# A change to a kernel

A Trainium2 kernel in raw Bass. Each change is traced through the code before it is run; then its result is given, and at the end why.

## The inputs

The reference program's inputs, by name, type and shape:

~~~text
x: float32 [128, 128, 256]
adj: float32 [128, 128]
L0_gnn_Wq: float32 [256, 256]
L0_gnn_bq: float32 [256]
L0_gnn_Wk: float32 [256, 256]
L0_gnn_bk: float32 [256]
L0_gnn_Wv: float32 [256, 256]
L0_gnn_bv: float32 [256]
L0_gnn_Wo: float32 [256, 256]
L0_gnn_bo: float32 [256]
L0_ffn_Wg: float32 [256, 8]
L0_ffn_bg: float32 [8]
L0_ffn_W1: float32 [8, 256, 384]
L0_ffn_b1: float32 [8, 384]
L0_ffn_W2: float32 [8, 384, 256]
L0_ffn_b2: float32 [8, 256]
~~~

## The kernel

This version passes the check below. Parts that the changes do not touch are left out, as marked.

~~~python
from contextlib import ExitStack
import concourse.bass as bass
from concourse import mybir
F32 = mybir.dt.float32
F32R = mybir.dt.float32r
BF16 = mybir.dt.bfloat16
I32 = mybir.dt.int32
U32 = mybir.dt.uint32
ALU = mybir.AluOpType
ACT = mybir.ActivationFunctionType
AX = mybir.AxisListType
P = 128
# ... lines 13 to 20 left out
def build(nc, x, adj, Wq, bq, Wk, bk, Wv, bv, Wo, bo, Wg, bg, W1, b1, W2, b2, out, x1_dram, rows_dram, expert_dram):
    GRAPHS, N, D = x.shape
    EXPERTS, _, HID = W1.shape
    TOKENS = GRAPHS * N
    KB = D // P
# ... lines 26 to 34 left out
    with ctx:
# ... lines 36 to 38 left out
        w2 = keep("w2", [P, 2, EXPERTS, HB * D], F32R)
        ident = keep("ident", [P, P], F32)
        slots = keep("slots", [P, TOP_K, GRAPHS], F32)
        outputs_at = keep("outputs_at", [P, TOP_K, GRAPHS], I32)
        top_scores = keep("top_scores", [P, TOP_K, GRAPHS], F32)
        counts = keep("counts", [P, EXPERTS], F32)
        count_rows = keep("count_rows", [P, EXPERTS], F32)
        setup_weights(nc, W1, W2, w1, w2, ident, EXPERTS, D, HID)
        attention(nc, x_rows, adj, Wq, bq, Wk, bk, Wv, bv, Wo, bo, Wg, bg, ident, slots, top_scores,
                  counts, count_rows, x1_dram, rows_dram, GRAPHS, D, EXPERTS, CAP)
        experts(nc, b1, b2, w1, w2, ident, counts, count_rows, slots, outputs_at, rows_dram, expert_dram, EXPERTS, D, HID, CAP,
                TILES, TOKENS * TOP_K // P)
        combine(nc, outputs_at, top_scores, x1_dram, expert_dram, out_rows, GRAPHS, D)
def setup_weights(nc, W1, W2, w1, w2, ident, EXPERTS, D, HID):
    KB, HB = D // P, HID // P
    with ExitStack() as ctx:
# ... lines 55 to 65 left out
        def _(sp):
            for n, (src, _, blocks, _) in enumerate(pieces):
                if n >= RING:
                    sp.wait_ge(split_low, n - RING + 1)
                sp.dma_start(raw[:, n % RING, :].rearrange("p (k h) -> p k h", k=blocks), src).then_inc(
# ... lines 71 to 77 left out
        def _(dve):
            for n, (_, dst, _, e) in enumerate(pieces):
                dve.wait_ge(split_high, n + 1)
                dve.tensor_tensor(dst[:, LOW, e, :], raw[:, n % RING, :], dst[:, HIGH, e, :],
                                  ALU.subtract).then_inc(split_low, 1)
# ... lines 83 to 85 left out
            pool.wait_ge(ident_zero, 1)
            pool.affine_select(out=ident[:], in_=ident[:], compare_op=ALU.not_equal, fill=1.0, base=0,
                               pattern=[[-1, P]], channel_multiplier=1).then_inc(ident_done, 1)
def attention(nc, x_rows, adj, Wq, bq, Wk, bk, Wv, bv, Wo, bo, Wg, bg, ident, slots, top_scores,
              counts, count_rows, x1_dram, rows_dram, GRAPHS, D, EXPERTS, CAP):
    KB, RG, HH = D // P, P // HEAD_DIM, HEADS * HEAD_DIM // P
    VW = HEAD_DIM + 1
# ... lines 93 to 101 stand in the diff
    with ExitStack() as ctx:
        def sb(name, shape, dt=F32):
            return ctx.enter_context(nc.sbuf_tensor(name, shape, dt))
        def pb(name, shape):
            return ctx.enter_context(nc.psum_tensor(name, shape, F32))
        def sem(name):
            return ctx.enter_context(nc.semaphore(name))
        raw = sb("attn_raw", [P, 4, KB * D])
        wall = sb("attn_w", [P, 2, 4, KB, D], F32R)
        wg = sb("wg", [P, KB, EXPERTS])
        bqk = sb("bqk", [P, 2, KB])
        bv_all = sb("bv_all", [P, D])
        bo_all = sb("bo_all", [P, D])
        bg_all = sb("bg_all", [P, EXPERTS])
        mask = sb("mask", [P, P])
# ... lines 117 to 127 stand in the diff
        v1 = sb("v1", [P, 4, HEADS, VW])
        scores = sb("scores", [P, 2, HEADS, P])
        row_max = sb("row_max", [P, 2, HEADS])
        neg_max = sb("neg_max", [P, 2, HEADS])
        probsT = sb("probsT", [P, HEADS, P])
        denom = sb("denom", [P, 2, HEADS])
# ... lines 134 to 144 stand in the diff
        top8 = sb("top8", [P, 4, 8])
        top8_at = sb("top8_at", [P, 4, 8], U32)
        top_at = sb("top_at", [P, 2, 2, TOP_K])
        chosen = sb("chosen", [P, 2, TOP_K, 2, EXPERTS])
        either = sb("either", [P, 2, 2, EXPERTS], BF16)
        place = sb("place", [P, 2, 2, EXPERTS])
        picked = sb("picked", [P, 2, TOP_K, 2, EXPERTS])
        slot_f = sb("slot_f", [P, 2, TOP_K, 2])
        slot_i = sb("slot_i", [P, 4, TOP_K, 2], I32)
        ps_s = pb("ps_s", [P, RG, 512])
        ps_qk = pb("ps_qk", [P, KB, 2 * P])
        ps_vo = pb("ps_vo", [P, 2, D])
        ps_t = pb("ps_t", [P, 512])[:, 0:KB * P]
        ps_o = pb("ps_o", [P, 512])
        o_ps = ps_o[:, 0:HEADS * VW].rearrange("p (h c) -> p h c", c=VW)
# ... lines 160 to 180 stand in the diff
        def run(eng, step):
            for t in range(HEAD_STEPS):
                step(t // UNROLL, t % UNROLL, lambda lag: t >= lag)
            with eng.Fori(HEAD_STEPS // UNROLL, GRAPHS // UNROLL) as base:
                for u in range(UNROLL):
                    step(base, u, lambda lag: True)
            for t in range(GRAPHS, GRAPHS + L_LAST):
                step(t // UNROLL, t % UNROLL, lambda lag: t - lag < GRAPHS)
        def graph(base, u, lag):
            return base * UNROLL + (u - lag)
        def turns(base, u, lag, ring):
# ... lines 192 to 197 stand in the diff
        @block.sync
        def _(sp):
            for k, w in enumerate((Wq, Wk, Wv, Wo)):
                sp.dma_start(raw[:, k, :].rearrange("p (k d) -> p k d", k=KB),
                             w.rearrange("(k p) d -> p k d", p=P)).then_inc(const_loaded, 16)
            sp.dma_start(mask[:], adj).then_inc(const_loaded, 16)
            sp.dma_start(wg[:], Wg.rearrange("(k p) e -> p k e", p=P)).then_inc(const_loaded, 16)
            for k, b in enumerate((bq, bk)):
                for blk in range(KB):
                    sp.dma_start(bqk[:, k, blk:blk + 1], b[blk * P:(blk + 1) * P].unsqueeze(1)).then_inc(
                        const_loaded, 16)
            for dst, b in ((bv_all, bv), (bo_all, bo), (bg_all, bg)):
# ... lines 210 to 218 stand in the diff
                    if old(base, u, L_S, 4):
# ... lines 220 to 231 stand in the diff
                if live(L_S):
                    i, par, cols = graph(base, u, L_S), (u - L_S) // 2 % 2, (u - L_S) % 2 * P
                    pe.wait_ge(qk_low, i + (2 if (u - L_S) % 2 == 0 else 1))
                    if live(L_PV + 1) and old(base, u, L_PV + 1, 0):
                        pe.wait_ge(pT_act, graph(base, u, L_PV + 1) + 1)
                        pe.wait_ge(pT_dve, graph(base, u, L_PV + 1) + 1)
                    if old(base, u, L_S, 1):
                        pe.wait_ge(max_done, i)
                    for hh in range(HH):
                        for n, (a, b) in enumerate(PASSES):
                            for r in range(RG):
                                rows = slice(r * HEAD_DIM, (r + 1) * HEAD_DIM)
# ... lines 244 to 248 left out
                if live(L_XT):
                    i = graph(base, u, L_XT)
                    pe.wait_ge(normed, i + 1)
                    if old(base, u, L_XT, 1):
                        pe.wait_ge(xT_low, i)
                    if live(L_OT + 1) and old(base, u, L_OT + 1, 0):
                        pe.wait_ge(oT_low, graph(base, u, L_OT + 1) + 1)
                    if live(L_GT + 1) and old(base, u, L_GT + 1, 0):
                        pe.wait_ge(gT_done, graph(base, u, L_GT + 1) + 1)
                    for kb in range(KB):
                        mm = pe.transpose(ps_t[:, kb * P:(kb + 1) * P], xn[:, (u - L_XT) % 2, kb * P:(kb + 1) * P],
                                          ident[:])
                    mm.then_inc(xT_mm, 1)
                if live(L_QK):
                    i, which, par = graph(base, u, L_QK), (u - L_QK) % 2, (u - L_QK) // 2 % 2
                    pe.wait_ge(xT_low, i + (2 if which == 0 else 1))
                    if old(base, u, L_QK, 1):
# ... lines 266 to 271 left out
                if live(L_V):
                    i, par, cols = graph(base, u, L_V), (u - L_V) // 2 % 2, (u - L_V) % 2 * P
                    pe.wait_ge(xT_low, i + 1)
                    if old(base, u, L_V, 1):
                        pe.wait_ge(v_done, i)
                    if live(L_X1 + 1) and old(base, u, L_X1 + 1, 0):
                        pe.wait_ge(x1_done, graph(base, u, L_X1 + 1) + 1)
                    for n, (kb, (a, b)) in enumerate((kb, ab) for kb in range(KB) for ab in PASSES):
                        mm = pe.matmul(ps_vo[:, 0, :], xT[a][:, par, kb, cols:cols + P], wall[:, b, 2, kb, :],
                                       start=n == 0, stop=n == 3 * KB - 1)
                    mm.then_inc(v_mm, 1)
                if live(L_PV):
                    i, buf = graph(base, u, L_PV), (u - L_PV) % 2
                    pe.wait_ge(exp_done, i + 1)
                    if live(L_S):
                        pe.wait_ge(max_done, graph(base, u, L_S) + 1)
                    elif old(base, u, L_PV, 1):
# ... lines 289 to 294 left out
                if live(L_TOP):
                    i, buf = graph(base, u, L_TOP), (u - L_TOP) % 2
                    pe.wait_ge(gT_done, i + 1)
                    if old(base, u, L_TOP, 1):
                        pe.wait_ge(logits_done, i)
                    if live(L_PV + 1):
                        pe.wait_ge(o_done, graph(base, u, L_PV + 1) + 1)
                    else:
                        pe.wait_ge(placed, graph(base, u, L_RANK) // 2 * 2)
# ... lines 304 to 306 left out
                if live(L_RANK) and (u - L_RANK) % 2 == 1:
                    pair, pp = pair_of(base, u, L_RANK), (u - L_RANK) // 2 % 2
                    pe.wait_ge(either_done, pair + 1)
                    if not live(L_TOP):
                        pe.wait_ge(logits_done, graph(base, u, L_RANK) + 1)
                        pe.wait_ge(placed, 2 * pair)
# ... lines 313 to 316 left out
                    pe.matmul(total_ps, ones[:], either[:, pp, 1, :], start=False, stop=True).then_inc(rank_mm, 1)
                if live(L_OT):
                    i, buf = graph(base, u, L_OT), (u - L_OT) % 2
                    pe.wait_ge(o_done, i + 1)
                    if old(base, u, L_OT, 1):
                        pe.wait_ge(oT_low, i)
                    if live(L_XT):
                        pe.wait_ge(xT_low, graph(base, u, L_XT) + 1)
                    if live(L_GT + 1) and old(base, u, L_GT + 1, 0):
                        pe.wait_ge(gT_done, graph(base, u, L_GT + 1) + 1)
# ... lines 327 to 329 left out
                if live(L_X1):
                    i, buf = graph(base, u, L_X1), (u - L_X1) % 2
                    pe.wait_ge(oT_low, i + 1)
                    if old(base, u, L_X1, 1):
                        pe.wait_ge(x1_done, i)
                    if live(L_V):
                        pe.wait_ge(v_done, graph(base, u, L_V) + 1)
                    for n, (kb, (a, b)) in enumerate((kb, ab) for kb in range(KB) for ab in PASSES):
                        mm = pe.matmul(ps_vo[:, 1, :], oT[a][:, buf, kb, :], wall[:, b, 3, kb, :],
                                       start=n == 0, stop=n == 3 * KB - 1)
                    mm.then_inc(proj_mm, 1)
                if live(L_PV):
                    i = graph(base, u, L_PV)
                    pe.wait_ge(v_done, i + 1)
                    if old(base, u, L_PV, 1):
                        pe.wait_ge(o_done, i)
                    if live(L_TOP) and old(base, u, L_TOP, 0):
                        pe.wait_ge(logits_done, graph(base, u, L_TOP) + 1)
                    if live(L_RANK) and (u - L_RANK) % 2 == 1:
                        pe.wait_ge(placed, 2 * pair_of(base, u, L_RANK) + 2)
                    pe.wait_ge(pT_act, i + 1)
                    pe.wait_ge(pT_dve, i + 1)
                    for h in range(HEADS):
                        mm = pe.matmul(o_ps[:, h, :], probsT[:, h, :], v1[:, (u - L_PV) % 4, h, :],
                                       start=True, stop=True)
                    mm.then_inc(pv_mm, 1)
                if live(L_GT):
                    i = graph(base, u, L_GT)
                    pe.wait_ge(normed2, i + 1)
                    if live(L_OT):
                        pe.wait_ge(oT_low, graph(base, u, L_OT) + 1)
                    if old(base, u, L_GT, 1):
                        pe.wait_ge(gT_done, i)
                    for kb in range(KB):
                        mm = pe.transpose(ps_t[:, kb * P:(kb + 1) * P],
                                          xn2[:, (u - L_GT) % 8, kb * P:(kb + 1) * P], ident[:])
# ... lines 366 to 370 left out
        def _(act):
# ... lines 372 to 378 left out
            def step(base, u, live):
                if live(L_PV):
                    i = graph(base, u, L_PV)
                    if old(base, u, L_PV, 1):
# ... lines 383 to 385 left out
                if live(L_QK):
                    i, which, par = graph(base, u, L_QK), (u - L_QK) % 2, (u - L_QK) // 2 % 2
                    if old(base, u, L_QK, 4):
# ... lines 389 to 393 left out
                if live(L_XT):
                    i, par, cols = graph(base, u, L_XT), (u - L_XT) // 2 % 2, (u - L_XT) % 2 * P
                    if old(base, u, L_XT, 4):
                        act.wait_ge(v_mm, i - 2)
                        act.wait_ge(qk_mm, i - 2 - (u - L_XT) % 2)
                    act.wait_ge(xT_mm, i + 1)
                    act.activation(xT[HIGH][:, par, :, cols:cols + P],
                                   ps_t[:].rearrange("p (k n) -> p k n", k=KB), ACT.Copy).then_inc(xT_high, 1)
                if live(L_S):
                    i, buf = graph(base, u, L_S), (u - L_S) % 2
# ... lines 404 to 408 left out
                if live(L_OT):
                    i, buf = graph(base, u, L_OT), (u - L_OT) % 2
                    if old(base, u, L_OT, 2):
# ... lines 412 to 415 left out
                if live(L_GT):
                    i, buf = graph(base, u, L_GT), (u - L_GT) % 2
                    if old(base, u, L_GT, 2):
# ... lines 419 to 424 left out
        def _(dve):
            dve.wait_ge(const_loaded, 16 * CONSTS)
            dve.wait_ge(const_high, 6)
            for k in range(4):
                dve.tensor_tensor(wall[:, LOW, k], raw[:, k, :].rearrange("p (k d) -> p k d", k=KB),
                                  wall[:, HIGH, k], ALU.subtract)
            dve.tensor_scalar(mask[:], mask[:], -1.0, 1.0, ALU.mult, ALU.add).then_inc(const_low, 1)
            dve.wait_ge(const_low, 1)
            dve.tensor_scalar(mask[:], mask[:], MASKED, None, ALU.mult).then_inc(const_low, 1)
# ... lines 434 to 437 left out
            dve.tensor_scalar(count_rows[:], expert_id[:], float(CAP), None, ALU.mult).then_inc(const_ready, 1)
            dve.wait_ge(const_ready, 1)
            def step(base, u, live):
                if live(L_S):
                    i, buf = graph(base, u, L_S), (u - L_S) % 2
                    if old(base, u, L_S, 2):
                        hold(dve, pT_mm, HH * (i - 1))
                    hold(dve, s_mm, i + 1)
                    for h in range(HEADS):
                        hh, r = h // RG, h % RG
                        m = dve.tensor_tensor_reduce(
                            scores[:, buf, h, :], ps_s[:, r, hh * P:(hh + 1) * P], mask[:], 1.0, -3.0e38,
                            ALU.add, ALU.max, row_max[:, buf, h:h + 1])
                    m.then_inc(max_done, 1)
# ... lines 452 to 457 stand in the diff
                    dve.tensor_tensor(xT[LOW][:, par, :, cols:cols + P],
                                      ps_t[:].rearrange("p (k n) -> p k n", k=KB),
                                      xT[HIGH][:, par, :, cols:cols + P], ALU.subtract).then_inc(xT_low, 1)
                if live(L_QK):
                    i, which, par = graph(base, u, L_QK), (u - L_QK) % 2, (u - L_QK) // 2 % 2
                    dve.wait_ge(qk_high, KB * i + KB)
                    for blk in range(KB):
                        low = dve.scalar_tensor_tensor(
                            out=qk[LOW][:, par, which, blk, :], in0=ps_qk[:, blk, :],
                            scalar=bqk[:, which, blk:blk + 1], in1=qk[HIGH][:, par, which, blk, :],
                            op0=ALU.add, op1=ALU.subtract)
                    low.then_inc(qk_low, 1)
                if live(L_V):
                    i, buf = graph(base, u, L_V), (u - L_V) % 4
                    if old(base, u, L_V, 4):
                        dve.wait_ge(pv_mm, i - 3)
                    dve.wait_ge(v_mm, i + 1)
                    dve.tensor_tensor(v1[:, buf, :, 0:HEAD_DIM],
                                      ps_vo[:, 0, :].rearrange("p (h c) -> p h c", c=HEAD_DIM),
                                      bv_all[:].rearrange("p (h c) -> p h c", c=HEAD_DIM),
                                      ALU.add).then_inc(v_done, 1)
                if live(L_PV):
                    i = graph(base, u, L_PV)
                    dve.wait_ge(pT_mm, i * HH + HH)
                    if old(base, u, L_PV, 1):
                        dve.wait_ge(pv_mm, i)
                    dve.tensor_copy(probsT[:, RG:2 * RG, :], ps_s[:, 1, :].rearrange("p (h n) -> p h n", h=RG)).then_inc(pT_dve, 1)
                if live(L_TOP):
                    i, k = graph(base, u, L_TOP), (u - L_TOP) % 4
                    if live(L_RANK) and (u - L_RANK) % 2 == 1:
                        dve.wait_ge(rank_mm, pair_of(base, u, L_RANK) + 1)
                    dve.wait_ge(gate_mm, i + 1)
                    dve.tensor_tensor(logits[:, k, :], gate_ps, bg_all[:],
                                      ALU.add).then_inc(logits_done, 1)
                if live(L_OT):
                    i, buf = graph(base, u, L_OT), (u - L_OT) % 2
                    dve.wait_ge(oT_high, i + 1)
# ... lines 495 to 507 stand in the diff
                    if old(base, u, L_SLOT, 8):
                        dve.wait_ge(scattered[k], 16 * 4 * (turns(base, u - 1, L_SLOT, 8) - 1))
                    dve.wait_ge(rank_mm, pair + 1)
                    dve.tensor_tensor(place[:, pp], rank_ps,
                                      count_rows[:].unsqueeze(1).broadcast_to([P, 2, EXPERTS]),
                                      ALU.add).then_inc(placed, 1)
                    dve.tensor_tensor(counts[:], total_ps, counts[:], ALU.add)
                    dve.wait_ge(placed, 2 * pair + 1)
                    dve.tensor_tensor(count_rows[:], total_ps, count_rows[:], ALU.add).then_inc(placed, 1)
                    for c in range(TOP_K):
                        dve.tensor_tensor(picked[:, pp, c], chosen[:, pp, c], place[:, pp],
                                          ALU.mult).then_inc(chain_slot, 1)
                    dve.wait_ge(chain_slot, 3 * pair + 2)
                    dve.tensor_reduce(slot_f[:, pp], picked[:, pp], AX.X, ALU.add).then_inc(chain_slot, 1)
                    dve.wait_ge(chain_slot, 3 * pair + 3)
# ... lines 523 to 535 stand in the diff
                    dve.max(top8[:, k, :], logits[:, k, :]).then_inc(chain_dve, 1)
# ... lines 537 to 543 stand in the diff
                    dve.max_index(top8_at[:, k, :], top8[:, k, :], logits[:, k, :]).then_inc(top_done, 1)
                    dve.tensor_copy(top_scores[:, :, bass.ds(i, 1)], top8[:, k, 0:TOP_K].unsqueeze(2))
# ... lines 546 to 552 stand in the diff
                    dve.wait_ge(top_done, i + 1)
                    dve.tensor_copy(top_at[:, pp], top8_at[:, k:k + 2, 0:TOP_K]).then_inc(chosen_done, 1)
                    dve.wait_ge(chosen_done, 3 * pair + 1)
                    for c in range(TOP_K):
                        dve.tensor_tensor(
                            chosen[:, pp, c], expert_id[:].unsqueeze(1).broadcast_to([P, 2, EXPERTS]),
                            top_at[:, pp, :, c].unsqueeze(2).broadcast_to([P, 2, EXPERTS]),
                            ALU.is_equal).then_inc(chosen_done, 1)
                    dve.wait_ge(chosen_done, 3 * pair + 3)
                    dve.tensor_tensor(either[:, pp], chosen[:, pp, 0], chosen[:, pp, 1],
                                      ALU.add).then_inc(either_done, 1)
                if live(L_PV):
                    i, buf = graph(base, u, L_PV), (u - L_PV) % 2
                    dve.wait_ge(pv_mm, i + 1)
                    dve.reciprocal(denom[:, buf, :], o_ps[:, :, HEAD_DIM]).then_inc(denom_done, 1)
                    if old(base, u, L_PV, 2):
                        dve.wait_ge(oT_mm, i - 1)
                    dve.wait_ge(denom_done, i + 1)
                    dve.tensor_tensor(o[:, buf, :].rearrange("p (h c) -> p h c", c=HEAD_DIM),
                                      o_ps[:, :, 0:HEAD_DIM],
                                      denom[:, buf, :].unsqueeze(2).broadcast_to([P, HEADS, HEAD_DIM]),
                                      ALU.mult).then_inc(o_done, 1)
            run(dve, step)
        @block.gpsimd
        def _(pool):
            pool.memset(before[:], 1.0).then_inc(chain_pool, 1)
            pool.wait_ge(chain_pool, 1)
            pool.affine_select(out=before[:], in_=before[:], compare_op=ALU.is_gt, fill=0.0, base=0,
                               pattern=[[1, P]], channel_multiplier=-1).then_inc(consts_pool, 1)
            pool.memset(ones[:], 1.0).then_inc(consts_pool, 1)
            for e in range(EXPERTS):
# ... lines 584 to 596 stand in the diff
                for _ in range(3):
                    then(pool.tensor_tensor(square, root, root, ALU.mult))
                    then(pool.tensor_tensor(square, square, shifted, ALU.mult))
                    then(pool.tensor_scalar(square, square, -0.5, 1.5, ALU.mult, ALU.add))
# ... lines 601 to 624 stand in the diff
                    pool.tensor_tensor(xres[:, k, :], xres[:, k, :], bo_all[:], ALU.add).then_inc(xres_biased, 1)
                if live(L_SLOT) and (u - L_SLOT) % 2 == 1:
                    i, pair = graph(base, u, L_SLOT), pair_of(base, u, L_SLOT)
                    k = (u - L_SLOT) // 2 % 4
                    hold(pool, slot_done, pair + 1)
                    for g in range(2):
                        for c in range(TOP_K):
                            pool.indirect_dma_start(
                                rows_dram, bass.IndirectOffsetOnAxis(slot_i[:, k, c, g:g + 1], axis=0),
                                xn2[:, (u - L_SLOT - 1 + g) % 8, :], None).then_inc(scattered[k], 16)
            run(pool, step)
            for k in range(4):
                pool.wait_ge(scattered[k], 64 * (GRAPHS // 8))
def experts(nc, b1, b2, w1, w2, ident, counts, count_rows, slots, outputs_at, rows_dram, expert_dram, EXPERTS, D, HID, CAP,
            TILES, FEWEST_TILES):
    KB, HB = D // P, HID // P
    UNROLL = 4
    L_XT, L_F1, L_HT, L_F2, L_STORE = 2, 3, 4, 5, 6
    HEAD_STEPS = -(-L_STORE // UNROLL) * UNROLL
    assert TILES % UNROLL == 0
    with ExitStack() as ctx:
        def sb(name, shape, dt=F32):
            return ctx.enter_context(nc.sbuf_tensor(name, shape, dt))
        def pb(name, shape):
            return ctx.enter_context(nc.psum_tensor(name, shape, F32))
        def sem(name):
            return ctx.enter_context(nc.semaphore(name))
        b1_all = sb("b1_all", [P, EXPERTS, HID])
        b2_all = sb("b2_all", [P, EXPERTS, D])
        zeros = sb("zeros", [P, D])
# ... lines 655 to 669 left out
        rows = sb("rows", [P, 4, D])
# ... lines 671 to 674 left out
        y = sb("y", [P, 4, D])
# ... lines 676 to 679 left out
        bias_loaded, padded = sem("bias_loaded"), sem("padded")
        rows_loaded = [sem(f"rows_loaded{k}") for k in range(4)]
        y_stored = [sem(f"y_stored{k}") for k in range(4)]
        (tile_iota, zeros_done, moved, table_step, table_done, xT_mm, xT_high, xT_low, h_mm, h_biased, gelu_done,
         hT_mm, hT_high, hT_low, y_mm, y_done) = (sem("e_" + n) for n in (
             "tile_iota zeros_done moved table_step table_done xT_mm xT_high xT_low h_mm h_biased gelu_done "
             "hT_mm hT_high hT_low y_mm y_done").split())
        def run(eng, step):
            for t in range(HEAD_STEPS):
                step(t // UNROLL, t % UNROLL, lambda lag: t >= lag)
            with eng.Fori(HEAD_STEPS // UNROLL, TILES // UNROLL) as base:
                for u in range(UNROLL):
                    step(base, u, lambda lag: True)
            for t in range(TILES, TILES + L_STORE + 1):
                step(t // UNROLL, t % UNROLL, lambda lag: t - lag < TILES)
        def tile(base, u, lag):
            return base * UNROLL + (u - lag)
        def turns(base, u, lag, ring):
            return base * (UNROLL // ring) + ((u - lag) // ring + 1)
        def old(base, u, lag, back):
            return not isinstance(base, int) or tile(base, u, lag) >= back
        block = ctx.enter_context(nc.Block())
        @block.gpsimd
        def _(pool):
# ... lines 704 to 706 left out
            for e in range(1, EXPERTS):
                if e > 1:
                    pool.wait_ge(moved, 2 * e - 2)
                pool.tensor_scalar(closer[:], slots[:], float(e * CAP), jump[:, e - 1:e], ALU.is_ge,
                                   ALU.mult).then_inc(moved, 1)
                pool.wait_ge(moved, 2 * e - 1)
                pool.tensor_tensor(moved_slots[:], (slots if e == 1 else moved_slots)[:], closer[:],
                                   ALU.add).then_inc(moved, 1)
# ... lines 715 to 717 left out
        def _(sp):
            sp.dma_start(b1_all[:], b1.partition_broadcast(P)).then_inc(bias_loaded, 16)
            sp.dma_start(b2_all[:], b2.partition_broadcast(P)).then_inc(bias_loaded, 16)
            sp.wait_ge(zeros_done, 1)
            for n in range(TILES - FEWEST_TILES):
                at = EXPERTS * CAP + n * P
                sp.dma_start(rows_dram[at:at + P, :], zeros[:]).then_inc(padded, 16)
            sp.wait_ge(table_done, 1)
            for e in range(EXPERTS):
                at = sp.value_load(pad_row[0:1, e:e + 1], min_val=e * CAP, max_val=(e + 1) * CAP - P)
                sp.dma_start(rows_dram[bass.ds(at, P), :], zeros[:]).then_inc(padded, 16)
            sp.wait_ge(padded, 16 * (TILES - FEWEST_TILES + EXPERTS))
            def tile_rows(base, u, lag):
                at = sp.value_load(tile_row[0:1, bass.ds(tile(base, u, lag), 1)], min_val=0,
                                   max_val=EXPERTS * CAP + (TILES - FEWEST_TILES - 1) * P)
                return bass.ds(at, P)
            def step(base, u, live):
                if live(L_STORE):
                    j, k = tile(base, u, L_STORE), (u - L_STORE) % 4
                    sp.wait_ge(y_done, j + 1)
                    sp.dma_start(expert_dram[bass.ds(j * P, P), :], y[:, k, :]).then_inc(y_stored[k], 16)
                if live(0):
                    j, k = tile(base, u, 0), u % 4
                    at = tile_rows(base, u, 0)
                    if old(base, u, 0, 4):
                        sp.wait_ge(xT_mm, j - 3)
                    sp.dma_start(rows[:, k, :], rows_dram[at, :]).then_inc(rows_loaded[k], 16)
            run(sp, step)
            for k in range(4):
                sp.wait_ge(y_stored[k], 16 * (TILES // 4))
        def expert_of(eng, base, u, lag):
            return eng.value_load(tile_expert[0:1, bass.ds(tile(base, u, lag), 1)], min_val=0, max_val=EXPERTS - 1)
        @block.tensor
        def _(pe):
            def step(base, u, live):
                if live(L_F2):
# ... lines 754 to 758 left out
                    for n, (hb, (a, b)) in enumerate((hb, ab) for hb in range(HB) for ab in PASSES):
                        mm = pe.matmul(ps_y[:, buf, 0:D], hT[a][:, buf, hb, :],
                                       w2[:, b, bass.ds(e, 1), hb * D:(hb + 1) * D],
# ... lines 762 to 774 left out
                if live(L_XT):
                    j, buf, k = tile(base, u, L_XT), (u - L_XT) % 2, (u - L_XT) % 4
                    pe.wait_ge(rows_loaded[k], 16 * turns(base, u, L_XT, 4))
                    if old(base, u, L_XT, 2):
# ... lines 779 to 782 left out
                    mm.then_inc(xT_mm, 1)
# ... lines 784 to 795 left out
        def _(act):
            def step(base, u, live):
                if live(L_XT):
                    j, buf = tile(base, u, L_XT), (u - L_XT) % 2
                    if old(base, u, L_XT, 2):
                        act.wait_ge(h_mm, j - 1)
                    act.wait_ge(xT_mm, j + 1)
# ... lines 803 to 819 left out
        def _(dve):
            n = [0]
            def then(instruction):
                instruction.then_inc(table_step, 1)
# ... lines 824 to 828 left out
            then(dve.tensor_scalar(tiles_of[:], counts[:], float(P - 1), None, ALU.add))
# ... lines 830 to 832 left out
            then(dve.tensor_scalar(jump[:], tiles_of[:], float(P), -float(CAP), ALU.mult, ALU.add))
            then(dve.tensor_copy(tiles_upto[:], tiles_of[0:1, :]))
            for e in range(1, EXPERTS):
                then(dve.tensor_tensor(tiles_upto[:, e:e + 1], tiles_upto[:, e - 1:e], tiles_of[0:1, e:e + 1], ALU.add))
            then(dve.memset(tile_expert_f[:], 0.0))
            then(dve.memset(tile_first[:], 0.0))
            for e in range(EXPERTS):
                then(dve.tensor_scalar(past[:], tile_f[:], tiles_upto[:, e:e + 1], None, ALU.is_ge))
                then(dve.tensor_tensor(tile_expert_f[:], tile_expert_f[:], past[:], ALU.add))
                then(dve.scalar_tensor_tensor(out=tile_first[:], in0=past[:], scalar=tiles_of[0:1, e:e + 1],
                                              in1=tile_first[:], op0=ALU.mult, op1=ALU.add))
            then(dve.tensor_tensor(tile_f[:], tile_f[:], tile_first[:], ALU.subtract))
            then(dve.tensor_scalar(tile_f[:], tile_f[:], float(P), None, ALU.mult))
            then(dve.scalar_tensor_tensor(out=tile_row_f[:], in0=tile_expert_f[:], scalar=float(CAP),
                                          in1=tile_f[:], op0=ALU.mult, op1=ALU.add))
# ... lines 848 to 852 left out
            def step(base, u, live):
                if live(L_F2):
                    j, buf, k = tile(base, u, L_F2), (u - L_F2) % 2, (u - L_F2) % 4
                    e = expert_of(dve, base, u, L_F2)
                    if old(base, u, L_F2, 4):
                        dve.wait_ge(y_stored[k], 16 * (turns(base, u, L_F2, 4) - 1))
                    dve.wait_ge(y_mm, j + 1)
                    dve.tensor_tensor(y[:, k, :].unsqueeze(1), ps_y[:, buf, 0:D].unsqueeze(1),
                                      b2_all[:, bass.ds(e, 1), :], ALU.add).then_inc(y_done, 1)
                if live(L_F1):
# ... lines 863 to 867 left out
                    dve.tensor_tensor(biased[:, buf, :].unsqueeze(1), ps_h[:, buf, 0:HID].unsqueeze(1),
                                      b1_all[:, bass.ds(e, 1), :], ALU.add).then_inc(h_biased, 1)
                if live(L_XT):
                    j, buf = tile(base, u, L_XT), (u - L_XT) % 2
                    dve.wait_ge(xT_high, j + 1)
                    dve.tensor_tensor(xT[LOW][:, buf], ps_xT[:, buf, 0:KB * P].rearrange("p (k n) -> p k n", k=KB),
                                      xT[HIGH][:, buf], ALU.subtract).then_inc(xT_low, 1)
                if live(L_HT):
                    j, buf = tile(base, u, L_HT), (u - L_HT) % 2
                    dve.wait_ge(hT_high, j + 1)
                    dve.tensor_tensor(hT[LOW][:, buf], ps_hT[:, buf, 0:HID].rearrange("p (k n) -> p k n", k=HB),
                                      hT[HIGH][:, buf], ALU.subtract).then_inc(hT_low, 1)
            run(dve, step)
def combine(nc, outputs_at, top_scores, x1_dram, expert_dram, out_rows, GRAPHS, D):
    UNROLL = 4
    with ExitStack() as ctx:
        def sb(name, shape, dt=F32):
            return ctx.enter_context(nc.sbuf_tensor(name, shape, dt))
        def sem(name):
            return ctx.enter_context(nc.semaphore(name))
        gates = sb("gates", [P, TOP_K, GRAPHS])
        gate_sum = sb("gate_sum", [P, GRAPHS])
        index = sb("index", [P, 4, TOP_K], I32)
        x1 = sb("c_x1", [P, 4, D])
        y = sb("c_y", [P, 4, TOP_K, D])
        part = sb("part", [P, 4, D])
        total = sb("total", [P, 4, D])
        x1_loaded = [sem(f"c_x1_loaded{k}") for k in range(4)]
        y_gathered = [sem(f"c_y_gathered{k}") for k in range(4)]
        out_stored = [sem(f"out_stored{k}") for k in range(4)]
        gate_step, gate_exp, gates_done, index_done, part_done, total_done, held = (sem("c_" + n) for n in (
            "gate_step gate_exp gates_done index_done part_done total_done held").split())
        block = ctx.enter_context(nc.Block())
        @block.sync
        def _(sp):
            def load(i, k, again):
                if again:
                    sp.wait_ge(part_done, i - 3)
                sp.dma_start(x1[:, k, :], x1_dram[bass.ds(i * P, P), :]).then_inc(x1_loaded[k], 16)
            def store(i, k):
                sp.wait_ge(total_done, i + 1)
                sp.dma_start(out_rows[bass.ds(i * P, P), :], total[:, k, :]).then_inc(out_stored[k], 16)
            for i in range(4):
                load(i, i, False)
            with sp.Fori(1, GRAPHS // UNROLL) as base:
                for u in range(UNROLL):
                    store(base * UNROLL + (u - UNROLL), u)
# ... lines 915 to 917 left out
            for k in range(4):
                sp.wait_ge(out_stored[k], 16 * (GRAPHS // 4))
# ... lines 920 to 943 left out
        def _(dve):
            dve.tensor_tensor(gate_sum[:], top_scores[:, 1, :], top_scores[:, 0, :], ALU.subtract).then_inc(gate_step, 1)
            dve.wait_ge(gate_exp, 1)
            dve.tensor_scalar(gate_sum[:], gates[:, 1, :], 1.0, None, ALU.add).then_inc(gate_step, 1)
# ... lines 948 to 950 left out
            dve.tensor_tensor(gates[:, 1, :], gates[:, 1, :], gates[:, 0, :], ALU.mult).then_inc(gates_done, 1)
            dve.wait_ge(gates_done, 1)
            def add(base, u, again):
# ... lines 954 to 959 left out
                dve.scalar_tensor_tensor(out=part[:, u, :], in0=y[:, u, 0, :], scalar=gates[:, 0, bass.ds(i, 1)],
                                         in1=x1[:, u, :], op0=ALU.mult, op1=ALU.add).then_inc(part_done, 1)
                dve.wait_ge(part_done, i + 1)
                dve.scalar_tensor_tensor(out=total[:, u, :], in0=y[:, u, 1, :], scalar=gates[:, 1, bass.ds(i, 1)],
                                         in1=part[:, u, :], op0=ALU.mult, op1=ALU.add).then_inc(total_done, 1)
# ... lines 965 to 992 left out
~~~

## The check

Each version is built for the chip and then run in the instruction-level simulator with its race detector on. The run must end, and the outputs must be finite and agree with the reference within bounds. A version can fail by a data race, a semaphore race, a deadlock, NaN or inf, wrong values, a read of memory that it has not written, or a refusal by the build. The simulator fills memory that was never written with NaN and refuses most reads of bytes that still belong to an earlier tile. The race detector takes semaphore waits and drains, with what follows from them, as order. Queue order serves between TensorE's matmuls and transposes, except in the row-tile case below; on another engine it does not order a compute instruction's write after an earlier compute instruction's read, whatever the distance. It also counts as data races, when nothing orders them, two engines on one PSUM bank and 32-partition quadrant, reads included; two matmuls from different row tiles of one tiling mode into one bank and quadrant; and two Pool instructions in which different Q7 cores both read or both write the same 16 partitions, the cores being counted from each operand's start partition. A wait on an engine's compute instruction covers its earlier compute instructions. Most reads of SBUF or PSUM bytes last written under another tensor's name are refused, padding included.

## Change 1, to the kernel above

~~~diff
--- before.py
+++ after.py
@@ -93,9 +93,9 @@
     SCALE = float(HEAD_DIM) ** -0.5
     UNROLL = 8
     CONSTS = 4 + 1 + 1 + 2 * KB + 3
-    L_STATS, L_NORM, L_XT, L_QK, L_V = 2, 4, 5, 7, 7
-    L_S, L_PV, L_OT, L_X1 = 9, 10, 11, 12
-    L_NORM2, L_GT, L_TOP, L_RANK, L_SLOT = 14, 15, 16, 17, 17
+    L_STATS, L_NEWTON, L_NORM, L_XT, L_QK, L_V = 2, 4, 5, 6, 8, 8
+    L_S, L_PV, L_OT, L_X1 = 10, 11, 12, 13
+    L_NEWTON2, L_NORM2, L_GT, L_TOP, L_RANK, L_SLOT = 16, 17, 18, 19, 20, 20
     L_LAST = L_SLOT + 1
     HEAD_STEPS = -(-L_LAST // UNROLL) * UNROLL
     assert GRAPHS % UNROLL == 0
@@ -117,11 +117,11 @@
         before = sb("before", [P, P], BF16)
         ones = sb("ones", [P, P], BF16)
         expert_id = sb("expert_id", [P, EXPERTS])
-        xin = sb("xin", [P, 4, D])
+        xin = sb("xin", [P, 8, D])
         stats = sb("stats", [P, 4, 6])
-        moments = sb("moments", [P, 4, 2])
-        newton = sb("newton", [P, 2, 2])
-        rstd = sb("rstd", [P, 4])
+        moments = sb("moments", [P, 2, 4, 2])
+        rstd = sb("rstd", [P, 2, 4])
+        newton = sb("newton", [P, 2, 2, 2])
         xn = sb("xn", [P, 2, D])
         xT = [sb(f"xT{h}", [P, 2, KB, 2 * P], F32R) for h in (HIGH, LOW)]
         qk = [sb(f"qk{h}", [P, 2, 2, KB, 2 * P], F32R) for h in (HIGH, LOW)]
@@ -134,11 +134,8 @@
         o = sb("o", [P, 2, D])
         oT = [sb(f"oT{h}", [P, 2, KB, P], F32R) for h in (HIGH, LOW)]
         xres = sb("xres", [P, 4, D])
-        x1 = sb("x1", [P, 4, D])
+        x1 = sb("x1", [P, 8, D])
         stats2 = sb("stats2", [P, 4, 6])
-        moments2 = sb("moments2", [P, 4, 2])
-        newton2 = sb("newton2", [P, 2, 2])
-        rstd2 = sb("rstd2", [P, 4])
         xn2 = sb("xn2", [P, 8, D])
         gT = sb("gT", [P, 2, KB, P])
         logits = sb("logits", [P, 4, EXPERTS])
@@ -160,21 +157,21 @@
         gate_ps = ps_o[:, 272:272 + EXPERTS]
         rank_ps = ps_o[:, 304:304 + 2 * EXPERTS].rearrange("p (g e) -> p g e", e=EXPERTS)
         total_ps = ps_o[:, 336:336 + EXPERTS]
-        x_loaded = [sem(f"x_loaded{k}") for k in range(4)]
+        x_loaded = [sem(f"x_loaded{k}") for k in range(8)]
         xres_loaded = [sem(f"xres_loaded{k}") for k in range(4)]
-        x1_stored = [sem(f"x1_stored{k}") for k in range(4)]
+        x1_stored = [sem(f"x1_stored{k}") for k in range(8)]
         scattered = [sem(f"scattered{k}") for k in range(4)]
         const_loaded, zero_stored = sem("const_loaded"), sem("zero_stored")
         (const_high, const_low, const_ready, consts_pool, chain_pool, chain_dve, held, stats_done, moments_done, normed,
          xT_mm, xT_high, xT_low, qk_mm, qk_high, qk_low, v_mm, v_done, s_mm, max_done, neg_done, exp_done,
          pT_mm, pT_act, pT_dve, pv_mm, denom_done, o_done, oT_mm, oT_high, oT_low, proj_mm, xres_biased,
          x1_done, stats2_done, moments2_done, normed2, gT_mm, gT_done, gate_mm, logits_done, top_done,
-         chosen_done, either_done, rank_mm, placed, chain_slot, slot_done, newton1_step, newton2_step) = (sem(n) for n in (
+         chosen_done, either_done, rank_mm, placed, chain_slot, slot_done, newton_step, newton_done) = (sem(n) for n in (
              "const_high const_low const_ready consts_pool chain_pool chain_dve held stats_done moments_done normed "
              "xT_mm xT_high xT_low qk_mm qk_high qk_low v_mm v_done s_mm max_done neg_done exp_done "
              "pT_mm pT_act pT_dve pv_mm denom_done o_done oT_mm oT_high oT_low proj_mm xres_biased "
              "x1_done stats2_done moments2_done normed2 gT_mm gT_done gate_mm logits_done top_done "
-             "chosen_done either_done rank_mm placed chain_slot slot_done newton1_step newton2_step").split())
+             "chosen_done either_done rank_mm placed chain_slot slot_done newton_step newton_done").split())
         def hold(eng, semaphore, count):
             eng.wait_ge(semaphore, count)
             eng.sem_inc(held, 1)
@@ -192,6 +189,9 @@
             return base * (UNROLL // ring) + ((u - lag) // ring + 1)
         def pair_of(base, u, lag):
             return base * (UNROLL // 2) + (u - lag) // 2
+        def newton_run(base, u, lag, newton_lag):
+            first = (u - lag) // 2 * 2 + newton_lag
+            return base * (UNROLL // 2) + ((first - L_NEWTON) // 2 + 1)
         def old(base, u, lag, back):
             return not isinstance(base, int) or graph(base, u, lag) >= back
         block = ctx.enter_context(nc.Block())
@@ -210,9 +210,9 @@
                 sp.dma_start(dst[:], b.partition_broadcast(P)).then_inc(const_loaded, 16)
             def step(base, u, live):
                 if live(0):
-                    i, k = graph(base, u, 0), u % 4
-                    if old(base, u, 0, 4):
-                        sp.wait_ge(normed, i - 3)
+                    i, k = graph(base, u, 0), u % 8
+                    if old(base, u, 0, 8):
+                        sp.wait_ge(normed, i - 7)
                     sp.dma_start(xin[:, k, :], x_rows[bass.ds(i * P, P), :]).then_inc(x_loaded[k], 16)
                 if live(L_S):
                     i, k = graph(base, u, L_S), (u - L_S) % 4
@@ -220,12 +220,12 @@
                         sp.wait_ge(x1_done, i - 3)
                     sp.dma_start(xres[:, k, :], x_rows[bass.ds(i * P, P), :]).then_inc(xres_loaded[k], 16)
                 if live(L_X1 + 1):
-                    i, k = graph(base, u, L_X1 + 1), (u - L_X1 - 1) % 4
+                    i, k = graph(base, u, L_X1 + 1), (u - L_X1 - 1) % 8
                     sp.wait_ge(x1_done, i + 1)
                     sp.dma_start(x1_dram[bass.ds(i * P, P), :], x1[:, k, :]).then_inc(x1_stored[k], 16)
             run(sp, step)
-            for k in range(4):
-                sp.wait_ge(x1_stored[k], 16 * (GRAPHS // 4))
+            for k in range(8):
+                sp.wait_ge(x1_stored[k], 16 * (GRAPHS // 8))
         @block.tensor
         def _(pe):
             def step(base, u, live):
@@ -452,6 +452,21 @@
                     dve.wait_ge(max_done, i + 1)
                     dve.tensor_scalar(neg_max[:, buf, :], row_max[:, buf, :], -1.0, None,
                                       ALU.mult).then_inc(neg_done, 1)
+                if live(L_NORM):
+                    i, k = graph(base, u, L_NORM), (u - L_NORM) % 4
+                    hold(dve, newton_done, newton_run(base, u, L_NORM, L_NEWTON))
+                    if old(base, u, L_NORM, 2):
+                        hold(dve, xT_mm, i - 1)
+                    dve.tensor_scalar(xn[:, k % 2, :], xin[:, (u - L_NORM) % 8, :], moments[:, 0, k, 0:1],
+                                      rstd[:, 0, k:k + 1], ALU.subtract, ALU.mult).then_inc(normed, 1)
+                if live(L_NORM2):
+                    i, k = graph(base, u, L_NORM2), (u - L_NORM2) % 8
+                    m = (k + 2) % 4
+                    hold(dve, newton_done, newton_run(base, u, L_NORM2, L_NEWTON2))
+                    if old(base, u, L_NORM2, 8):
+                        hold(dve, scattered[k // 2], 64 * (turns(base, u, L_NORM2, 8) - 1))
+                    dve.tensor_scalar(xn2[:, k, :], x1[:, k, :], moments[:, 1, m, 0:1],
+                                      rstd[:, 1, m:m + 1], ALU.subtract, ALU.mult).then_inc(normed2, 1)
                 if live(L_XT):
                     i, par, cols = graph(base, u, L_XT), (u - L_XT) // 2 % 2, (u - L_XT) % 2 * P
                     dve.wait_ge(xT_high, i + 1)
@@ -495,13 +510,12 @@
                     dve.tensor_tensor(oT[LOW][:, buf], ps_t[:].rearrange("p (k n) -> p k n", k=KB),
                                       oT[HIGH][:, buf], ALU.subtract).then_inc(oT_low, 1)
                 if live(L_X1):
-                    i, k = graph(base, u, L_X1), (u - L_X1) % 4
-                    if old(base, u, L_X1, 4):
-                        dve.wait_ge(x1_stored[k], 16 * turns(base, u, L_X1, 4) - 16)
-                        dve.wait_ge(normed2, i - 3)
+                    i, k = graph(base, u, L_X1), (u - L_X1) % 8
+                    if old(base, u, L_X1, 8):
+                        dve.wait_ge(x1_stored[k], 16 * turns(base, u, L_X1, 8) - 16)
                     dve.wait_ge(xres_biased, i + 1)
                     dve.wait_ge(proj_mm, i + 1)
-                    dve.tensor_tensor(x1[:, k, :], ps_vo[:, 1, :], xres[:, k, :], ALU.add).then_inc(x1_done, 1)
+                    dve.tensor_tensor(x1[:, k, :], ps_vo[:, 1, :], xres[:, k % 4, :], ALU.add).then_inc(x1_done, 1)
                 if live(L_SLOT) and (u - L_SLOT) % 2 == 1:
                     i, pair = graph(base, u, L_SLOT), pair_of(base, u, L_SLOT)
                     pp, k = (u - L_SLOT) // 2 % 2, (u - L_SLOT) // 2 % 4
@@ -523,13 +537,13 @@
                     dve.tensor_copy(slot_i[:, k], slot_f[:, pp]).then_inc(slot_done, 1)
                     dve.tensor_copy(slots[:, :, bass.ds(graph(base, u, L_SLOT + 1), 2)], slot_f[:, pp])
                 if live(L_X1):
-                    i, k = graph(base, u, L_X1), (u - L_X1) % 4
+                    i, k = graph(base, u, L_X1), (u - L_X1) % 8
                     dve.wait_ge(x1_done, i + 1)
-                    dve.bn_stats(stats2[:, k, :], x1[:, k, :]).then_inc(stats2_done, 1)
+                    dve.bn_stats(stats2[:, k % 4, :], x1[:, k, :]).then_inc(stats2_done, 1)
                 if live(L_STATS):
-                    i, k = graph(base, u, L_STATS), (u - L_STATS) % 4
-                    dve.wait_ge(x_loaded[k], 16 * turns(base, u, L_STATS, 4))
-                    dve.bn_stats(stats[:, k, :], xin[:, k, :]).then_inc(stats_done, 1)
+                    i, k = graph(base, u, L_STATS), (u - L_STATS) % 8
+                    dve.wait_ge(x_loaded[k], 16 * turns(base, u, L_STATS, 8))
+                    dve.bn_stats(stats[:, k % 4, :], xin[:, k, :]).then_inc(stats_done, 1)
                 if live(L_TOP):
                     i, k = graph(base, u, L_TOP), (u - L_TOP) % 4
                     hold(dve, logits_done, i + 1)
@@ -537,7 +551,7 @@
                 if live(L_X1):
                     i, k = graph(base, u, L_X1), (u - L_X1) % 4
                     hold(dve, stats2_done, i + 1)
-                    dve.bn_aggr(moments2[:, k, :], stats2[:, k, :]).then_inc(moments2_done, 1)
+                    dve.bn_aggr(moments[:, 1, (k + 2) % 4, :], stats2[:, k, :]).then_inc(moments2_done, 1)
                 if live(L_TOP):
                     i, k = graph(base, u, L_TOP), (u - L_TOP) % 4
                     hold(dve, chain_dve, i + 1)
@@ -546,7 +560,7 @@
                 if live(L_STATS):
                     i, k = graph(base, u, L_STATS), (u - L_STATS) % 4
                     hold(dve, stats_done, i + 1)
-                    dve.bn_aggr(moments[:, k, :], stats[:, k, :]).then_inc(moments_done, 1)
+                    dve.bn_aggr(moments[:, 0, k, :], stats[:, k, :]).then_inc(moments_done, 1)
                 if live(L_TOP) and (u - L_TOP) % 2 == 1:
                     i, pair = graph(base, u, L_TOP), pair_of(base, u, L_TOP)
                     pp, k = (u - L_TOP) // 2 % 2, (u - L_TOP) % 4 - 1
@@ -584,13 +598,15 @@
                 pool.memset(expert_id[:, e:e + 1], float(e)).then_inc(consts_pool, 1)
             pool.wait_ge(const_loaded, 16 * CONSTS)
             ROUND = 14
-            def rsqrt(done, pair, var, root, tmp):
+            def rsqrt(run_before, var, root, shifted, square):
                 n = [0]
                 def then(instruction):
-                    instruction.then_inc(done, 1)
                     n[0] += 1
-                    hold(pool, done, pair * ROUND + n[0])
-                shifted, square = tmp[:, 0, :], tmp[:, 1, :]
+                    if n[0] == ROUND:
+                        instruction.then_inc(newton_done, 1)
+                    else:
+                        instruction.then_inc(newton_step, 1)
+                        hold(pool, newton_step, run_before * (ROUND - 1) + n[0])
                 then(pool.tensor_scalar(shifted, var, EPS, None, ALU.add))
                 then(pool.tensor_scalar(root.bitcast(I32), shifted.bitcast(I32), -0.5, RSQRT_MAGIC,
                                         ALU.mult, ALU.add))
@@ -601,24 +617,15 @@
                     then(pool.tensor_tensor(root, square, root, ALU.mult))
                 assert n[0] == ROUND
             def step(base, u, live):
-                if live(L_NORM):
-                    i, k = graph(base, u, L_NORM), (u - L_NORM) % 4
-                    if k % 2 == 0:
-                        hold(pool, moments_done, i + 2)
-                        rsqrt(newton1_step, pair_of(base, u, L_NORM), moments[:, k:k + 2, 1], rstd[:, k:k + 2], newton)
-                    if old(base, u, L_NORM, 2):
-                        hold(pool, xT_mm, i - 1)
-                    pool.tensor_scalar(xn[:, k % 2, :], xin[:, k, :], moments[:, k, 0:1], rstd[:, k:k + 1],
-                                       ALU.subtract, ALU.mult).then_inc(normed, 1)
-                if live(L_NORM2):
-                    i, k = graph(base, u, L_NORM2), (u - L_NORM2) % 4
-                    if k % 2 == 0:
-                        hold(pool, moments2_done, i + 2)
-                        rsqrt(newton2_step, pair_of(base, u, L_NORM2), moments2[:, k:k + 2, 1], rstd2[:, k:k + 2], newton2)
-                    if old(base, u, L_NORM2, 8):
-                        hold(pool, scattered[(u - L_NORM2) // 2 % 4], 64 * (turns(base, u, L_NORM2, 8) - 1))
-                    pool.tensor_scalar(xn2[:, (u - L_NORM2) % 8, :], x1[:, k, :], moments2[:, k, 0:1],
-                                       rstd2[:, k:k + 1], ALU.subtract, ALU.mult).then_inc(normed2, 1)
+                if (live(L_NEWTON) or live(L_NEWTON2)) and u % 2 == 0:
+                    norms = slice(0 if live(L_NEWTON) else 1, 2 if live(L_NEWTON2) else 1)
+                    if live(L_NEWTON):
+                        hold(pool, moments_done, graph(base, u, L_NEWTON) + 2)
+                    if live(L_NEWTON2):
+                        hold(pool, moments2_done, graph(base, u, L_NEWTON2) + 2)
+                    k = (u - L_NEWTON) % 4
+                    rsqrt(pair_of(base, u, L_NEWTON), moments[:, norms, k:k + 2, 1], rstd[:, norms, k:k + 2],
+                          newton[:, 0, norms, :], newton[:, 1, norms, :])
                 if live(L_OT):
                     k = (u - L_OT) % 4
                     pool.wait_ge(xres_loaded[k], 16 * turns(base, u, L_OT, 4))
~~~

### Trace

1. The hunks in order.
 - Lags: `L_NEWTON = 4` and `L_NEWTON2 = 16` are new. NORM is now 5, XT 6, QK/V 8, S 10, PV 11, OT 12, X1 13, NORM2 17, GT 18, TOP 19, RANK/SLOT 20.
 - SBUF: `xin` and `x1` grow to 8 slots. `moments`, `rstd` and `newton` gain a norm axis, and `moments2`, `newton2` and `rstd2` go.
 - Semaphores: `x_loaded` and `x1_stored` become 8 each; `newton_step` and `newton_done` replace two others. `newton_run` is new.
 - SP: xin and x1 rings are 8 deep.
 - DVE: takes over both normalisations. X1 loses its `normed2` wait. `bn_aggr` targets `moments[:, 0, k]` and `moments[:, 1, (k + 2) % 4]`.
 - Pool: one joint `rsqrt` per even step covers both norms.

2. Loop bounds. `L_LAST` is 21, so `HEAD_STEPS` is 24. The tail runs t = GRAPHS to GRAPHS+20. The last SLOT pair falls at t = GRAPHS+19, inside the tail.

3. SP ring of xin. Graph i overwrites slot i%8 after `normed >= i-7`, which means graph i-8 is normalised. The stats read of i-8 precedes that on DVE, through moments_done and the Newton run. For i=8, normed>=1 comes from step 5. x1 slot k is reused by graph i after `x1_stored[k] >= 16*turns-16`. For i=8 (t=21, base 2, u=5), turns = 2*1+((5-13)//8+1) = 2, giving 16. Correct.

4. Does dropping `dve.wait_ge(normed2, i - 3)` leave x1 open? NORM2 now reads x1 on DVE. Graph 8's X1 is at t=21, while graph 0's NORM2 is at t=17. DVE waits in between on its own later instructions (for example `x1_done` and `stats2_done`), and these cover the earlier read. Closed.

5. Semaphore counts of `rsqrt`. Each run increments `newton_step` 13 times and `newton_done` once. `run_before = pair_of(base,u,L_NEWTON)` is 0 at t=4, 1 at t=6 and 6 at t=16. Holds reach run_before*13+n, and run t is number (t-4)/2+1. NORM of graph 0 (t=5): first = 0+4, run 1. NORM2 of graph 0 (t=17): first = 0+16, run 7, which is the run at t=16. Counts agree.

6. Does the unheld 14th operation leave the scratch open? The next run first writes `shifted`, last read by a held operation. It then waits on its own first increment, and a wait on an instruction covers earlier ones, so `square` and `root` are safe. Closed.

7. xn2 ring: NORM2 k=(u-17)%8 waits `scattered[k // 2]`. The scatter of graphs 0,1 uses semaphore (21-20)//2%4 = 0, with four increments of 16 = 64. For graph 8 (t=25) turns is 2, so the wait is for 64. Correct.

8. Norm 0 slots. Graph i's `bn_aggr` writes slot i%4 at t=i+2. Newton at t=i+4 uses k=(u-4)%4=i%4. NORM at t=i+5 uses i%4. All agree.

9. Norm 1 slots: do writer, Newton and reader name the same slot?
 - Writer: `moments[:, 1, (k + 2) % 4, :]` with k=(u-13)%4, so graph j goes to (j+2)%4. Graphs 0,1,2,3 go to slots 2,3,0,1 at t=13,14,15,16.
 - Newton: `k = (u - L_NEWTON) % 4` serves both norms. At t=16, k=0, so it takes slots 0,1 for norm 1. The hold is `moments2_done >= 2`, meaning graphs 0 and 1, whose data is in slots 2,3.
 - Reader: NORM2 has `m = (k + 2) % 4`, so graph 0 reads `rstd[:, 1, 2]`.
 The offset of 2 would need L_NEWTON2-L_NEWTON congruent to 2 modulo 4. Here it is 12, congruent to 0. Newton works on the wrong pair.

10. Run 7 on Pool, t=16. In the head `live(L_NEWTON2)` is true, so norms is 0:2. The first operation reads `moments[:, 0:2, 0:2, 1]`. Norm 1 slot 0 was written by graph 2 at DVE step 15. It is covered: Pool holds `moments_done >= 14`, graph 13's aggregate, later in DVE step 15 than the X1 one. Norm 1 slot 1 is written by graph 3 in DVE step 16, and no Pool wait names it (moments2_done 4 would be needed). DVE step 16 holds only newton run (14-4)/2+1 = 6, so it does not wait for run 7 either. The pair is therefore unordered, a race by the detector's rule. In time, Pool's operation follows graph 13's aggregate in DVE step 15 almost at once unless Pool is behind. DVE has a long step with PE waits before graph 3's aggregate. The likely order is that Pool reads bytes that nobody has written.

11. Is the read of `rstd[:, 1, 2]` by DVE at t=17 fed by anything? Runs at t=4..14 have norms 0:1, since `live(L_NEWTON2)` is false. Run t=16 writes slots 0,1 of norm 1. Run t=18 writes slots 2,3, but it holds `moments_done >= 16`, which is graph 15's aggregate late in DVE step 17, after NORM2 in the same step. So NORM2 of graph 0 reads `rstd[:, 1, 2:3]` before any write on every schedule. The memory is NaN or an older tensor's bytes.

12. Steady state. Run t=j+16 computes graphs j+2,j+3 from moments, the latter racing. NORM2 of graph j reads the slot last written by run j+14. Even without the first reads, those values could race or be stale.

13. Operand rules. The Pool operands are SBUF only: [P, norms, 2] strided views of equal shape. DVE `tensor_scalar` takes two fp32 [P,1] scalars, which the Trainium skill's Vector engine page allows when the dtypes match. SBUF growth is about 4 KiB each for xin and x1; the total cannot be formed from the printed lines.

14. Deadlock? NORM2 at t=17 needs run 7, which needs moments_done 14 and moments2_done 2, both from DVE steps up to 15. Pool's scatter at step t holds `slot_done` from DVE's same step and blocks nothing earlier. None.

15. Weighing. The slot mismatch is certain. Its first effect should be a read of never-written bytes: likely norm 1 slot 1 of `moments` by Pool at t=16, and in every case `rstd[:, 1, 2]` by DVE at t=17. The unordered access of `moments[:, 1, 1]` is a certain race too, but its second access probably comes after the unwritten read. NaN is the same event under another name. The forecast is a failure by a read of unwritten memory, with the race or NaN as the other names it could be met under.

Verdict before the run: it reads memory that it has not written, or goes out of bounds (chance of passing: 3 in 100).

### Result

The version read memory that it had not written, or went out of bounds.

~~~text
RuntimeError: Attempt to read data for sbuf tensor moments (id: 28) accessed memory that's partially uninitialized
~~~

## Trying a fix

Step 9 found it. The message's `moments` is the tensor whose norm 1 slots 0 and 1 the Newton run of step 10 reads before both are written. Writer and NORM2 must use slot i % 4, because `L_NEWTON2 - L_NEWTON` is 12, a multiple of 4.

~~~diff
--- before.py
+++ after.py
@@ -462,5 +462,5 @@
                 if live(L_NORM2):
                     i, k = graph(base, u, L_NORM2), (u - L_NORM2) % 8
-                    m = (k + 2) % 4
+                    m = k % 4
                     hold(dve, newton_done, newton_run(base, u, L_NORM2, L_NEWTON2))
                     if old(base, u, L_NORM2, 8):
@@ -552,5 +552,5 @@
                     i, k = graph(base, u, L_X1), (u - L_X1) % 4
                     hold(dve, stats2_done, i + 1)
-                    dve.bn_aggr(moments[:, 1, (k + 2) % 4, :], stats2[:, k, :]).then_inc(moments2_done, 1)
+                    dve.bn_aggr(moments[:, 1, k, :], stats2[:, k, :]).then_inc(moments2_done, 1)
                 if live(L_TOP):
                     i, k = graph(base, u, L_TOP), (u - L_TOP) % 4
~~~

Graphs 0 and 1 now fill slots 0 and 1 at t=13 and 14, the run at t=16 reads them under `moments2_done >= 2`, and NORM2 reads the same slots. Graph 4 overwrites slot 0 at t=17 only after graph 0's NORM2 and DVE's wait on `stats2_done`. Counts and lags stay. What remains is a second fault hidden behind the early stop, perhaps in left-out PE or ACT lines; a pass is likely. Chance of passing: 88 in 100.

The patched version passed the check.

The pass confirms the shared slot number and shows no second fault under this check; the patched version was not run on a chip. The patch cures the fault, adds no wait, moves no lag and gives up no part of the change. Its two hunks were run only together. By the arithmetic, `L_NEWTON2 = 14` would also fit the offset of 2, since 14 - 4 is 2 modulo 4, but that was not run.

## Why change 1 failed

The rule, from the check and the message, is that most reads of SBUF or PSUM, the read of `moments` here among them, need bytes already written, under the tensor's own name. The kernel before the change indexed `moments2` and `rstd2` by one `k` in writer, Newton and reader, under a hold on `moments2_done` for both graphs of the pair.

On a chip. By the code, a chip would be harmed too (not run): at t=17 NORM2 of graph 0 reads `rstd[:, 1, 2:3]`, which run t=18 first writes, after waiting for a later DVE aggregate.

The trace in hindsight. Step 9 decided it and holds, with step 10 naming the exact slot: norm 1 slot 1, read at t=16 while the hold asks only for `moments2_done` 2. The message fits step 10's likely order, Pool reading before graph 3's aggregate. Step 11's read of `rstd` was not reached in the run but follows from the code. The unordered pair of step 10 is gone in the patched version: slots 0 and 1 are next overwritten at t=17 and t=18, after NORM2 at t=17 has held Newton run 7. Step 13's "about 4 KiB each" rested on `D`, which is 256 by the printed shape of `x`.

To carry over. When two pipelined stages are merged into one operation that indexes both rings with one slot number, compute that number for the first joint run and compare it with the slot that each writer and reader uses. The lag difference modulo the ring size gives the offset needed, here 12 modulo 4 = 0.
